# A change to a kernel

A Trainium2 kernel in Tile for eight cores. Each change is traced through the code before it is run; then its result is given, and at the end why.

## The inputs

From the reference program:

~~~python
kernel_name = 'mk_conv_seq_d2_conv_nchw96_r2_2b335a'
~~~

The reference program's inputs, by name, type and shape, before any split over the cores:

~~~text
x: bfloat16 [8, 48, 112, 112]
L0_conv_norm1_g: bfloat16 [48]
L0_conv_norm1_b: bfloat16 [48]
L0_conv_qkv_w: bfloat16 [48, 144]
L0_conv_qkv_b: bfloat16 [144]
L0_conv_proj_w: bfloat16 [48, 48]
L0_conv_proj_b: bfloat16 [48]
L0_conv_rel_bias_table: bfloat16 [169, 3]
L0_conv_norm2_g: bfloat16 [48]
L0_conv_norm2_b: bfloat16 [48]
L0_conv_fc1_w: bfloat16 [48, 192]
L0_conv_fc1_b: bfloat16 [192]
L0_conv_fc2_w: bfloat16 [192, 48]
L0_conv_fc2_b: bfloat16 [48]
L1_conv_dw_w: bfloat16 [48, 1, 7, 7]
L1_conv_dw_b: bfloat16 [48]
L1_conv_ln_g: bfloat16 [48]
L1_conv_ln_b: bfloat16 [48]
L1_conv_w1: bfloat16 [192, 48]
L1_conv_b1: bfloat16 [192]
L1_conv_grn_g: bfloat16 [192]
L1_conv_grn_b: bfloat16 [192]
L1_conv_w2: bfloat16 [48, 192]
L1_conv_b2: bfloat16 [48]
~~~

## The kernel

This version passes the check below.

~~~python
import numpy as np
import ml_dtypes
from contextlib import ExitStack
from concourse import mybir, bass
from concourse.ap import AP
from concourse.libnrt import PhysicalAddress, get_dma_mask_from_physical, logical_to_physical_core_id
BF = mybir.dt.bfloat16
F32 = mybir.dt.float32
ALU = mybir.AluOpType
ACTF = mybir.ActivationFunctionType
NB = ml_dtypes.bfloat16
HW = 12544
HALF = 6272
P = 112
def input_shard_spec():
    return {"x": (("core_a", "core_b", "hbm"), None, None, None)}
def _consts():
    c = {}
    c["ident"] = np.eye(128, dtype=NB)
    fl = np.zeros((128, 128), NB)
    for o in (0, 64):
        for m in range(49):
            fl[48 - m, o + m] = 1
    c["flip"] = fl
    cb = np.zeros((112, 112), np.float32)
    for o in (0, 64):
        cb[o:o + 48, o:o + 48] = np.eye(48) - 1.0 / 48
    c["cblk"] = cb
    du = np.zeros((48, 112), NB)
    du[:, 0:48] = np.eye(48)
    du[:, 64:112] = np.eye(48)
    c["dupI"] = du
    s48 = np.zeros((1, 112), NB)
    s48[0, 48] = 1
    c["sel48"] = s48
    mk = np.zeros((112, 2), np.float32)
    mk[0:49, 0] = 1
    mk[48, 1] = 1
    mk[64:112, 1] = 1
    c["mab"] = mk
    hi = np.zeros((112, 2), NB)
    hi[0:48, 0] = 1
    hi[64:112, 1] = 1
    c["halfind"] = hi
    hm = np.zeros((112, 3), np.float32)
    for o in (0, 64):
        for h in range(3):
            hm[o + 16 * h:o + 16 * h + 16, h] = 1
    c["hmask"] = hm
    om = np.zeros((128, 3, 128), NB)
    for r0 in (0, 64):
        for h in range(3):
            om[r0:r0 + 49, h, r0 + 16 * h:r0 + 16 * h + 16] = 1
        om[r0:r0 + 49, 0, r0 + 48:r0 + 64] = 1
    c["onesm"] = om
    big = np.zeros((42, 14, 120), NB)
    for ho in range(14):
        for cc in range(6):
            for dy in range(7):
                big[cc * 7 + dy, ho, cc * 20 + ho + dy] = 1
    c["big"] = big
    dm = np.zeros((42, 6), np.float32)
    for cc in range(6):
        dm[cc * 7:cc * 7 + 7, cc] = 1
    c["dmask"] = dm
    ds = np.zeros((128, 128), np.float32)
    for p in range(128):
        ds[p % 64, p] = 1
        ds[p % 64 + 64, p] = 1
    c["dupsel"] = ds
    c["ones"] = np.ones((128, 128), np.float32)
    packs = {}
    for name, keys, dt in (("pb", ("ident", "halfind", "dupI", "sel48", "flip", "onesm"), NB), ("pf", ("cblk", "hmask", "mab", "dmask", "dupsel", "ones"), np.float32)):
        w, offs = 0, {}
        for k in keys:
            offs[k] = (w, c[k].shape)
            w += int(np.prod(c[k].shape[1:]))
        t = np.zeros((128, w), dt)
        for k in keys:
            o, sh = offs[k]
            t[0:sh[0], o:o + int(np.prod(sh[1:]))] = c[k].reshape(sh[0], -1)
        packs[name] = (t, offs)
    packs["big"] = (c["big"].reshape(42, -1), None)
    z = np.zeros((48, HALF), NB)
    z[47] = 1
    packs["zeros"] = (z, None)
    return packs
    return c
def kernel(tc, ins, outs):
    nc = tc.nc
    ctx = ExitStack()
    with ctx:
        _body(tc, nc, ctx, ins, outs)
def _body(tc, nc, ctx, ins, outs):
    ctx.enter_context(nc.allow_non_contiguous_dma(reason="small parameter layouts"))
    ctx.enter_context(nc.allow_low_precision(reason="bf16 activations"))
    PK = _consts()
    C = {k: nc.inline_tensor(v[0], name="c_" + k) for k, v in PK.items()}
    main = ctx.enter_context(tc.tile_pool(name="main", bufs=1))
    xf = ins["x"][:, :, :, :].rearrange("b c h w -> (b c) (h w)")
    nc.scalar.preload_act_table_set("natural_log_exp_and_others")
    def mt(shape, dt, name):
        return main.tile(shape, dt, name=name)
    def col(ap):
        return ap.rearrange("(c o) -> c o", o=1)
    xs = mt([128, HALF], BF, "xs")
    cpb = mt([128, PK["pb"][0].shape[1]], BF, "cpb")
    nc.scalar.dma_start(out=cpb[:], in_=C["pb"][:, :])
    def xload(a, b):
        nc.sync.dma_start(out=xs[0:48, a * 112:b * 112], in_=xf[:, (3 + a) * 112:(3 + b) * 112])
        if b < 56:
            nc.sync.dma_start(out=xs[64:112, a * 112:b * 112], in_=xf[:, (59 + a) * 112:(59 + b) * 112])
        else:
            nc.sync.dma_start(out=xs[64:112, a * 112:53 * 112], in_=xf[:, (59 + a) * 112:112 * 112])
            nc.sync.dma_start(out=xs[64:112, 53 * 112:HALF], in_=xf[:, 0:336])
    xload(49, 56)
    cpf = mt([128, PK["pf"][0].shape[1]], F32, "cpf")
    def const(pk, t, key):
        o, sh = PK[pk][1][key]
        v = t[0:sh[0], o:o + int(np.prod(sh[1:]))]
        return v.rearrange("p (a b) -> p a b", a=sh[1]) if len(sh) == 3 else v
    halfind, ident, dupI, sel48, flip, onesm = (const("pb", cpb, k) for k in ("halfind", "ident", "dupI", "sel48", "flip", "onesm"))
    cblk, hmask, mab, dmask, dupsel, ones = (const("pf", cpf, k) for k in ("cblk", "hmask", "mab", "dmask", "dupsel", "ones"))
    V = mt([48, 16], BF, "V")
    nc.vector.memset(V[:], 0.0)
    vcol = {}
    def vload(src, name, eng=nc.scalar):
        i = len(vcol)
        vcol[name] = i
        eng.dma_start(out=V[:, i:i + 1], in_=col(src))
    def wload(src, n, name, eng=nc.scalar):
        t = mt([48, n], BF, name)
        eng.dma_start(out=t[:], in_=src)
        return t
    wraw = wload(ins["L0_conv_qkv_w"][:, :], 144, "wraw")
    nc.scalar.dma_start(out=cpf[:], in_=C["pf"][:, :])
    nc.scalar.dma_start(out=xs[48:49, :], in_=C["zeros"][47:48, :])
    nc.scalar.dma_start(out=xs[49:64, :], in_=C["zeros"][0:15, :])
    vload(ins["L0_conv_norm1_g"][:], "g1", nc.sync)
    vload(ins["L0_conv_norm1_b"][:], "b1", nc.sync)
    brow = mt([1, 3, 192], BF, "brow")
    nc.sync.dma_start(out=brow[:, 0, 0:144], in_=ins["L0_conv_qkv_b"][:].rearrange("(o n) -> o n", o=1))
    xload(0, 7)
    vload(ins["L0_conv_qkv_b"][96:144], "bv", nc.sync)
    vload(ins["L0_conv_proj_b"][:], "pb", nc.sync)
    wpr = wload(ins["L0_conv_proj_w"][:, :], 48, "wpr", nc.sync)
    for a in (7, 21, 35):
        xload(a, a + 14)
    biasT = mt([49, 147], BF, "biasT")
    tabT = nc.dram_tensor("tabT", [3, 169], BF)
    nc.gpsimd.dma_start(out=tabT[:, :], in_=ins["L0_conv_rel_bias_table"][:, :].rearrange("k h -> h k"))
    x1 = mt([128, HALF], BF, "x1")
    arena = mt([128, 24576], BF, "arena")
    xnw = arena[0:P, 0:6272].rearrange("p (w n) -> p w n", n=49)
    kb = [arena[0:P, 8192 + 2048 * i:10240 + 2048 * i].rearrange("p (w n) -> p w n", n=128) for i in range(2)]
    vb = [arena[:, 12288 + 6144 * i:18432 + 6144 * i].rearrange("p (w h n) -> p w h n", h=3, n=128) for i in range(2)]
    zt = mt([128, 1], BF, "zt")
    nc.vector.memset(zt[:], 0.0)
    nc.gpsimd.memset(arena[0:P, 8192:10240], 0.0)
    _bias_gather(nc, main, biasT, tabT)
    nc.gpsimd.memset(arena[0:P, 10240:12288], 0.0)
    nc.vector.memset(arena[:, 12288:18432], 0.0)
    nc.scalar.copy(arena[:, 18432:24576], AP(zt[:].tensor, zt[:].offset, [list(zt[:].ap[0]), [0, 6144]]))
    mhalf = mt([128, 14], F32, "mhalf")
    nc.gpsimd.memset(mhalf[:], -0.5)
    phalf = mt([128, 2], F32, "phalf")
    nc.gpsimd.memset(phalf[:], 0.5)
    late = ExitStack()
    mid = late.enter_context(tc.tile_pool(name="mid", bufs=1))
    work = late.enter_context(tc.tile_pool(name="work", bufs=2))
    PS = {}
    def ps1(tag="m"):
        return PS["a"].tile([128, 512], F32, name="ps_" + tag, tag=tag, bufs={"m": 4, "s": 2, "o": 2}[tag])
    def ps2():
        return ps1().rearrange("p (a b) -> p a b", a=1)
    PS["a"] = ctx.enter_context(tc.tile_pool(name="psa", bufs=1, space=bass.MemoryType.PSUM))
    def split2(ap):
        return ap.rearrange("p (a b) -> p a b", a=2)
    def vdup(names, tname):
        i, n = vcol[names[0]], len(names)
        pt = ps2()
        nc.tensor.matmul(pt[0:P, 0, 0:n], dupI, V[:, i:i + n], start=True, stop=True)
        t = mt([P, n], F32, tname)
        nc.vector.tensor_copy(t[:], pt[0:P, 0, 0:n])
        return {k: t[:, j:j + 1] for j, k in enumerate(names)}
    def vraw(name):
        return V[:, vcol[name]:vcol[name] + 1]
    def centered(w, g, n, name, b, k):
        bsel = mt([48, P], BF, name + "_bs")
        nc.vector.memset(bsel[:], 0.0)
        nc.vector.tensor_copy(bsel[:, 48:49], b)
        wg = mt([P, n], F32, name + "_wg")
        pd = ps2()
        nc.tensor.matmul(pd[0:P, 0, 0:n], dupI, w, start=True, stop=True)
        nc.vector.tensor_scalar(wg[:], pd[0:P, 0, 0:n], g, None, ALU.mult)
        pe = ps2()
        nc.tensor.matmul(pe[0:P, 0, 0:n], cblk, wg[:], start=True, stop=False)
        nc.tensor.matmul(pe[0:P, 0, 0:n], bsel[:], w, start=False, stop=False)
        nc.tensor.matmul(pe[0:P, 0, 0:n], sel48, brow[:, k, 0:n], start=False, stop=True)
        return pe
    def blk(name, m=128):
        t = mt([P, m], BF, name)
        nc.vector.memset(t[:], 0.0)
        return t
    def wbias(w_dup_ap, b, extra, name, mul=1.0):
        n = extra.shape[0]
        pt = ps2()
        m = w_dup_ap.shape[1]
        for o in range(0, 128, m):
            nc.tensor.matmul(pt[o:o + m, 0, 0:1], w_dup_ap, b, start=True, stop=True)
        o = mt([n, 1], F32, name)
        nc.vector.tensor_tensor(o[:], pt[0:n, 0, 0:1], extra, ALU.add)
        if mul != 1.0:
            nc.vector.tensor_scalar(o[:], o[:], mul, None, ALU.mult)
        return o
    VD = vdup(["g1", "b1", "bv", "pb"], "VD")
    pt = centered(wraw[:], VD["g1"], 144, "w1", vraw("b1"), 0)
    wq = blk("wq")
    wk = blk("wk")
    wv = blk("wv", 48)
    for o, k in ((0, 0), (64, 1)):
        s = slice(o, o + 48)
        nc.vector.tensor_scalar(wq[:, o:o + 48], pt[0:P, 0, 0:48], mab[:, k:k + 1], 0.25, ALU.mult, ALU.mult)
        nc.vector.tensor_copy(wk[s, o:o + 48], pt[s, 0, 48:96])
        nc.vector.tensor_copy(wv[s, :], pt[s, 0, 96:144])
    wp = blk("wp")
    pwp = ps2()
    nc.tensor.matmul(pwp[0:P, 0, 0:48], dupI, wpr[:], start=True, stop=True)
    for o in (0, 64):
        nc.vector.tensor_copy(wp[o:o + 48, o:o + 48], pwp[o:o + 48, 0, 0:48])
    ptv = ps2()
    nc.tensor.matmul(ptv[0:48, 0, 0:1], wraw[:, 96:144], vraw("b1"), start=True, stop=True)
    bv = mt([48, 1], BF, "bv")
    nc.vector.tensor_tensor(bv[:], ptv[0:48, 0, 0:1], VD["bv"][0:48, :], ALU.add)
    pb = wbias(wp[0:48, 0:64], bv[:], VD["pb"], "pb")
    expb = mt([128, 147], BF, "expb")
    def bias_prep():
        pbx = ps2()
        nc.tensor.matmul(pbx[:, 0, 0:147], flip[0:49, :], biasT[:], start=True, stop=True)
        nc.scalar.activation(expb[:], pbx[:, 0, 0:147], ACTF.Exp)
    counter = [0]
    def uid():
        counter[0] += 1
        return counter[0]
    def ln_sq(t, i):
        sqt = work.tile([P, 784], BF, name="sqt", bufs=3)
        nc.vector.tensor_tensor(sqt[:], t[0:P, 784 * i:784 * i + 784], t[0:P, 784 * i:784 * i + 784], ALU.mult)
        return sqt
    def ln_st(t, i, sqt):
        a = 784 * i
        pst = ps1()
        for j in range(7):
            m = 128 if j < 6 else 112
            nc.tensor.matmul(pst[0:m, 2 * j:2 * j + 2], t[0:P, a + 112 * j:a + 112 * j + m], halfind, start=True, stop=True)
            nc.tensor.matmul(pst[0:m, 14 + 2 * j:16 + 2 * j], sqt[:, 112 * j:112 * j + m], halfind, start=True, stop=True)
        return pst
    def ln_var(pst, eps):
        mm = work.tile([112, 14], F32, name="mm", bufs=4)
        nc.scalar.activation(mm[:], pst[0:112, 0:14], ACTF.Square, scale=1.0 / 48)
        var = work.tile([112, 14], F32, name="var", bufs=4)
        nc.vector.scalar_tensor_tensor(var[:], pst[0:112, 14:28], 1.0 / 48, mm[:], ALU.mult, ALU.subtract)
        nc.vector.tensor_scalar(var[:], var[:], 0.0, eps, ALU.max, ALU.add)
        return var
    def ln_rs(var, on_act):
        rs = mt([112, 14], BF, f"rs{uid()}")
        if on_act:
            nc.scalar.activation(var[:], var[:], ACTF.Ln)
            nc.scalar.activation(rs[:], var[:], ACTF.Exp, scale=-0.5)
        else:
            nc.gpsimd.tensor_tensor(rs[:], var[:], mhalf[0:112, :], ALU.pow)
        return rs
    rsbs = [mt([112, 14, 64], BF, f"rsb{k}") for k in range(3)]
    for r in rsbs:
        nc.gpsimd.memset(r[:], 0.0)
        nc.gpsimd.memset(r[:, 0:14:2, 48:49], 1.0)
    rcount = [0]
    def ln_x(rs):
        r = rsbs[rcount[0] % 3]
        rcount[0] += 1
        nc.gpsimd.tensor_copy(r[:, :, 0:48], rep(rs[:], 2, 48))
        return r
    def ln_rows(out, rsb, r0, nr):
        for j in range(nr):
            nc.tensor.matmul(out[:, 112 * j:112 * j + 112], rsb[:, 2 * (r0 + j):2 * (r0 + j) + 2, :].rearrange("p a b -> p (a b)"),
                             ident[0:112, 0:112], start=True, stop=True)
    wdw = mt([42, 8, 7], BF, "wdw")
    nc.sync.dma_start(out=wdw[:], in_=ins["L1_conv_dw_w"][:, :, :, :].rearrange("(g c) o y x -> (c o y) g x", c=6))
    bigc = mid.tile([42, 14, 120], BF, name="bigc")
    nc.sync.dma_start(out=bigc[:], in_=C["big"][:, :].rearrange("p (a b) -> p a b", a=14))
    wsel = mid.tile([42, 6, 8, 7], BF, name="wsel")
    dwbf = mt([84, 8], F32, "dwbf")
    def wsel_prep():
        for cc in range(6):
            nc.vector.tensor_scalar(wsel[:, cc, :, :], wdw[:], dmask[:, cc:cc + 1], None, ALU.mult)
        nc.vector.tensor_copy(dwbf[:], dwb[:])
    Tw = mid.tile([120, 56, 84], BF, name="Tw")
    def tw_prep(ho, eng):
        pt = ps1()
        nc.tensor.matmul(pt[0:120, 0:336], bigc[:, ho, :], wsel[:].rearrange("p c g x -> p (c g x)"), start=True, stop=True)
        dst = Tw[:].rearrange("p k (c o) -> p c k o", c=6)[:, :, :, ho]
        eng(dst, pt[0:120, 0:336].rearrange("p (c k) -> p c k", c=6))
    dwb = mt([84, 8], BF, "dwb")
    _load_dwb(nc, dwb, ins["L1_conv_dw_b"])
    def mlp_in(w, g, b, k, name):
        pt = centered(w, g, 192, name, b, k)
        wc = mt([P, 3, 128], BF, name + "_c")
        for T in range(2):
            nc.vector.tensor_scalar(wc[:, T, :], pt[0:P, 0, 0:128], mab[:, T:T + 1], None, ALU.mult)
            nc.vector.tensor_scalar(wc[:, 2, 64 * T:64 * T + 64], pt[0:P, 0, 128:192], mab[:, T:T + 1], None, ALU.mult)
        return wc
    def load_fb(src, name, eng=nc.sync):
        a = mt([128, 1], BF, name + "a")
        b = mt([128, 1], BF, name + "b")
        eng.dma_start(out=a[:], in_=col(src[0:128]))
        s2 = src[128:192]
        eng.dma_start(out=b[0:64, :], in_=col(s2))
        eng.dma_start(out=b[64:128, :], in_=col(s2))
        return a[:], b[:]
    w1r = wload(ins["L0_conv_fc1_w"][:, :], 192, "w1r", nc.sync)
    vload(ins["L0_conv_norm2_g"][:], "g2", nc.sync)
    vload(ins["L0_conv_norm2_b"][:], "b2", nc.sync)
    vload(ins["L0_conv_fc2_b"][:], "fb2", nc.sync)
    nc.sync.dma_start(out=brow[:, 1, :], in_=ins["L0_conv_fc1_b"][:].rearrange("(o n) -> o n", o=1))
    w2a = mt([128, 3, 128], BF, "w2a")
    nc.vector.memset(w2a[:], 0.0)
    nc.sync.dma_start(out=w2a[:, 0, 0:48], in_=ins["L0_conv_fc2_w"][0:128, :])
    nc.sync.dma_start(out=w2a[:, 1, 64:112], in_=ins["L0_conv_fc2_w"][0:128, :])
    nc.sync.dma_start(out=w2a[0:64, 2, 0:48], in_=ins["L0_conv_fc2_w"][128:192, :])
    nc.sync.dma_start(out=w2a[64:128, 2, 64:112], in_=ins["L0_conv_fc2_w"][128:192, :])
    L = {}
    def w_prep1():
        vd = vdup(["g2", "b2", "fb2"], "VD2")
        L[0] = mlp_in(w1r[:], vd["g2"], vraw("b2"), 1, "m0")
        L["fb2"] = vd["fb2"]
    w1n = mt([128, 2, 48], BF, "w1n")
    nc.sync.dma_start(out=w1n[:, 0, :], in_=ins["L1_conv_w1"][0:128, :])
    nc.sync.dma_start(out=w1n[0:64, 1, :], in_=ins["L1_conv_w1"][128:192, :])
    w1t = mt([48, 192], BF, "w1t")
    vload(ins["L1_conv_ln_g"][:], "lg", nc.sync)
    vload(ins["L1_conv_ln_b"][:], "lb", nc.sync)
    vload(ins["L1_conv_b2"][:], "cb2", nc.sync)
    nc.sync.dma_start(out=brow[:, 2, :], in_=ins["L1_conv_b1"][:].rearrange("(o n) -> o n", o=1))
    u01 = mt([128, 48], BF, "u01")
    u2 = mt([128, 48], BF, "u2")
    w2n = mt([48, 192], BF, "w2n")
    nc.sync.dma_start(out=w2n[:], in_=ins["L1_conv_w2"][:, :])
    gga, ggb = load_fb(ins["L1_conv_grn_g"], "gg", nc.sync)
    gba, gbb = load_fb(ins["L1_conv_grn_b"], "gb", nc.sync)
    def w_prep2():
        ptt = ps2()
        nc.tensor.matmul(ptt[0:48, 0, 0:128], w1n[:, 0, :], ident, start=True, stop=True)
        nc.tensor.matmul(ptt[0:48, 0, 128:192], w1n[0:64, 1, :], ident[0:64, 0:64], start=True, stop=True)
        nc.vector.tensor_copy(w1t[:], ptt[0:48, 0, 0:192])
        L["vd3"] = vdup(["lg", "lb", "cb2"], "VD3")
        L[1] = mlp_in(w1t[:], L["vd3"]["lg"], vraw("lb"), 2, "m1")
    v2a = mt([128, 3, 128], BF, "v2a")
    nc.vector.memset(v2a[:], 0.0)
    upad = mt([128, 2, 64], BF, "upad")
    nc.vector.memset(upad[:], 0.0)
    ob = mt([P, 1], F32, "ob")
    ggf = mt([128, 2], F32, "ggf")
    def w_prep3():
        ptu = ps2()
        nc.tensor.matmul(ptu[:, 0, 0:48], w2n[:, 0:128], ident[0:48, 0:48], start=True, stop=True)
        for o in (0, 64):
            nc.tensor.matmul(ptu[o:o + 64, 0, 48:96], w2n[:, 128:192], ident[0:48, 0:48], start=True, stop=True)
        nc.vector.tensor_copy(u01[:], ptu[:, 0, 0:48])
        nc.vector.tensor_copy(u2[:], ptu[:, 0, 48:96])
        nc.vector.tensor_copy(upad[:, 0, 0:48], u01[:])
        nc.vector.tensor_copy(upad[0:64, 1, 0:48], u2[0:64, :])
        pb2 = ps2()
        for o in (0, 64):
            nc.tensor.matmul(pb2[o:o + 64, 0, 0:1], upad[:, 0, :], gba, start=True, stop=False)
            nc.tensor.matmul(pb2[o:o + 64, 0, 0:1], upad[:, 1, :], gbb, start=False, stop=True)
        nc.vector.tensor_tensor(ob[:], pb2[0:P, 0, 0:1], L["vd3"]["cb2"], ALU.add)
        nc.vector.tensor_copy(ggf[:, 0:1], gga)
        nc.vector.tensor_copy(ggf[:, 1:2], ggb)
    st = [dict() for _ in range(8)]
    ORD = (7, 0, 1, 2, 3, 4, 5, 6)
    def a_sq(p):
        st[p]["sq"] = ln_sq(xs, ORD[p])
    def a_st(p):
        st[p]["pst"] = ln_st(xs, ORD[p], st[p]["sq"])
    def a_var(p):
        st[p]["var"] = ln_var(st[p]["pst"], 1e-5)
    def a_rs(p):
        st[p]["rsb"] = ln_x(ln_rs(st[p]["var"], True))
    def a_apply(p):
        i = ORD[p]
        w0 = 16 * i
        for ra, nr in ((0, 4), (4, 3)):
            bc = ps1()
            ln_rows(bc, st[p]["rsb"], ra, nr)
            xin = xs[0:P, (7 * i + ra) * 112:(7 * i + ra + nr) * 112].rearrange("p (r w) -> p r w", r=nr)
            bin_ = bc[0:P, 0:nr * 112].rearrange("p (r w) -> p r w", r=nr)
            dst = xnw[:, w0:w0 + 16, 7 * ra:7 * ra + 7 * nr].rearrange("p j (r c) -> p r j c", c=7)
            nc.vector.tensor_tensor(dst[:, :, 0:15, :], xin[:, :, 3:108].rearrange("p r (j c) -> p r j c", c=7),
                                    bin_[:, :, 3:108].rearrange("p r (j c) -> p r j c", c=7), ALU.mult)
            nc.vector.tensor_tensor(dst[:, :, 15, 0:4], xin[:, :, 108:112], bin_[:, :, 108:112], ALU.mult)
            nc.vector.tensor_tensor(dst[:, :, 15, 4:7], xin[:, :, 0:3], bin_[:, :, 0:3], ALU.mult)
    def a_q(p):
        i = ORD[p]
        w0 = 16 * i
        q = st[p]["q"] = work.tile([P, 784], BF, name="q")
        for s in range(2):
            pq = ps1()
            nc.tensor.matmul(pq[:, 0:392], wq[:], xnw[:, w0 + 8 * s:w0 + 8 * s + 8, :], start=True, stop=True)
            st[p]["pq", s] = pq
    def a_qe(p):
        for s in range(2):
            nc.scalar.copy(st[p]["q"][:, 392 * s:392 * s + 392], st[p]["pq", s][0:P, 0:392])
    def a_qm(p):
        qm = st[p]["qm"] = work.tile([P, 3, 784], BF, name="qm")
        for h in range(3):
            nc.vector.tensor_scalar(qm[:, h, :], st[p]["q"][:], hmask[:, h:h + 1], None, ALU.mult)
    def a_k(p):
        w0 = 16 * ORD[p]
        for s in range(2):
            pk = st[p]["pk", s] = ps1()
            nc.tensor.matmul(pk[:, 0:392], wk[:], xnw[:, w0 + 8 * s:w0 + 8 * s + 8, :], start=True, stop=True)
    def a_ke(p):
        for s in range(2):
            for o in (0, 64):
                nc.vector.tensor_copy(kb[p % 2][o:o + 48, 8 * s:8 * s + 8, o:o + 49],
                                      st[p]["pk", s][o:o + 48, 0:392].rearrange("p (j n) -> p j n", n=49))
    def a_v(p, s):
        i = ORD[p]
        pv = st[p]["pv", s] = [ps1(), ps1()]
        for j in range(8):
            for k, o in ((0, 0), (1, 64)):
                nc.tensor.matmul(pv[k][o:o + 49, 48 * j:48 * j + 48], xnw[o:o + 48, 16 * i + 8 * s + j, :], wv[o:o + 48, :], start=True, stop=True)
    def a_ve(p, s):
        pv = st[p]["pv", s]
        for k, o in ((0, 0), (1, 64)):
            srcp = pv[k][o:o + 49, 0:384].rearrange("p (j h d) -> p j h d", h=3, d=16)
            nc.scalar.copy(_diag(vb[p % 2], o, 49, 8 * s, 8, o), srcp)
    SG = ((0, 3), (3, 3), (6, 3), (9, 3), (12, 2), (14, 2))
    def a_s(p, g):
        i = ORD[p]
        if g == 0:
            st[p]["PR"] = work.tile([128, 16, 147], BF, name="PR")
            st[p]["PT"] = work.tile([128, 16, 147], BF, name="PT")
        PR, PT, qm = st[p]["PR"], st[p]["PT"], st[p]["qm"]
        for w0, n in SG[2 * g:2 * g + 2]:
            pss = ps1("s")
            for j in range(n):
                w = w0 + j
                nc.tensor.matmul(pss[:, 147 * j:147 * j + 147], kb[p % 2][:, w, :], qm[:, :, 49 * w:49 * w + 49], start=True, stop=True)
            nc.scalar.activation(PR[:, w0:w0 + n, :], pss[:, 0:147 * n], ACTF.Exp)
        w0, n = SG[2 * g][0], 2 * SG[2 * g][1]
        nc.gpsimd.tensor_tensor(PT[:, w0:w0 + n, :], PR[:, w0:w0 + n, :], rep(expb[:], 1, n), ALU.mult)
    def a_pv(p, s):
        i = ORD[p]
        PT = st[p]["PT"]
        po = st[p]["po", s] = ps1("o")
        for j in range(8):
            w = 8 * s + j
            for h in range(3):
                nc.tensor.matmul(po[:, 49 * j:49 * j + 49], vb[p % 2][:, w, h, :], PT[:, w, 49 * h:49 * h + 49], start=(h == 0), stop=(h == 2))
    def a_sum(p, s):
        i = ORD[p]
        PT = st[p]["PT"]
        if s == 0:
            st[p]["at"] = work.tile([P, 784], BF, name="at")
        psm = ps1()
        for h in range(3):
            nc.tensor.matmul(psm[:, 0:392], onesm[:, h, :], PT[:, 8 * s:8 * s + 8, 49 * h:49 * h + 49], start=(h == 0), stop=(h == 2))
        st[p]["psm", s] = psm
    def a_rcp(p, s):
        psm = st[p]["psm", s]
        lnv = work.tile([P, 392], F32, name="lnv")
        nc.scalar.activation(lnv[:], psm[0:P, 0:392], ACTF.Ln)
        rcp = st[p]["rcp", s] = work.tile([P, 392], BF, name="rcp")
        st[p]["exp"] = nc.scalar.activation(rcp[:], lnv[:], ACTF.Exp, scale=-1.0)
    def a_at(p, s):
        nc.vector.tensor_tensor(st[p]["at"][:, 392 * s:392 * s + 392], st[p]["po", s][0:P, 0:392], st[p]["rcp", s][:], ALU.mult)
    def a_proj(p):
        i = ORD[p]
        at4 = st[p]["at"][:].rearrange("p (j r c) -> p r j c", r=7, c=7)
        r0 = 7 * i
        for ra, rb in ((0, 4), (4, 7)):
            nr = rb - ra
            pp = ps1()
            pv3 = pp[:, 0:112 * nr].rearrange("p (r w) -> p r w", r=nr)
            nc.tensor.matmul(pv3[:, :, 3:108], wp[:], at4[:, ra:rb, 0:15, :], start=True, stop=True)
            nc.tensor.matmul(pv3[:, :, 108:112], wp[:], at4[:, ra:rb, 15, 0:4], start=True, stop=True)
            nc.tensor.matmul(pv3[:, :, 0:3], wp[:], at4[:, ra:rb, 15, 4:7], start=True, stop=True)
            cs = slice((r0 + ra) * 112, (r0 + rb) * 112)
            nc.vector.scalar_tensor_tensor(x1[0:P, cs], pp[0:P, 0:112 * nr], pb[:], xs[0:P, cs], ALU.add, ALU.add)
    def a_sq2(p):
        st[p]["sq2"] = ln_sq(x1, ORD[p])
    def a_st2(p):
        st[p]["pst2"] = ln_st(x1, ORD[p], st[p]["sq2"])
    def a_var2(p):
        st[p]["var2"] = ln_var(st[p]["pst2"], 1e-5)
    def a_rs2(p):
        m1[ORD[p]]["rs"] = ln_rs(st[p]["var2"], p < 6)
    m1 = [dict() for _ in range(8)]
    def run(f, p, *a):
        if 0 <= p < 8:
            f(p, *a)
    E = mybir.EngineType
    CE = {E.PE, E.Activation, E.DVE, E.Pool}
    with ExitStack():
        a_sq(0)
        a_st(0)
        a_var(0)
        a_rs(0)
        a_sq(1)
        a_st(1)
        a_apply(0)
        a_var(1)
        a_rs(1)
        a_sq(2)
        a_q(0)
        a_k(0)
        a_qe(0)
        a_qm(0)
        a_ke(0)
        a_st(2)
        a_apply(1)
        a_var(2)
        a_rs(2)
        a_sq(3)
        a_v(0, 0)
        wsel_prep()
        bias_prep()
        for t in range(0, 11):
            run(a_at, t - 2, 1)
            run(a_s, t, 0)
            run(a_proj, t - 2)
            run(a_pv, t - 1, 0)
            run(a_sum, t - 1, 0)
            run(a_q, t + 1)
            run(a_rcp, t - 1, 0)
            run(a_qe, t + 1)
            run(a_s, t, 1)
            run(a_qm, t + 1)
            run(a_st, t + 3)
            if t:
                run(a_v, t, 0)
            run(a_var, t + 3)
            run(a_ve, t, 0)
            run(a_rs, t + 3)
            run(a_pv, t - 1, 1)
            run(a_k, t + 1)
            run(a_ke, t + 1)
            run(a_at, t - 1, 0)
            run(a_s, t, 2)
            run(a_sum, t - 1, 1)
            run(a_rcp, t - 1, 1)
            run(a_st2, t - 3)
            run(a_var2, t - 3)
            run(a_v, t, 1)
            run(a_ve, t, 1)
            run(a_rs2, t - 3)
            run(a_apply, t + 2)
            run(a_sq, t + 4)
            run(a_sq2, t - 2)
            if t in (2, 3, 4):
                (w_prep1, w_prep2, w_prep3)[t - 2]()
            for ho in range(2 * t, min(2 * t + 2, 14)):
                tw_prep(ho, nc.scalar.copy if ho % 2 else nc.vector.tensor_copy)
    def ln_b(xn, t, i, rs):
        a = 784 * i
        for s, r0, nr in ((0, 0, 4), (1, 4, 3)):
            bc = ps1()
            ln_rows(bc, rs, r0, nr)
            n = 112 * nr
            nc.vector.tensor_tensor(xn[:, 448 * s:448 * s + n], t[0:P, a + 448 * s:a + 448 * s + n], bc[0:P, 0:n], ALU.mult)
    def fc1(xn, wc, T, s, write):
        ph = ps1("so"[(T + s) % 2])
        nc.tensor.matmul(ph[:, 0:392], wc[:, T, :], xn[:, 392 * s:392 * s + 392], start=True, stop=True)
        write(T, s, ph)
    def fc2(h, s, ws):
        pf = ps1()
        for T in range(3):
            nc.tensor.matmul(pf[:, 0:392], ws[:, T, :], h(T, s), start=(T == 0), stop=(T == 2))
        return pf
    xd = nc.dram_tensor("xd", [8, 48, 20, 112], BF)
    yd = nc.dram_tensor("yd", [8, 48, 14, 112], BF)
    z3 = AP(C["zeros"][:, :].tensor, 0, [[336, 48], [112, 3], [1, 112]])
    nc.sync.dma_start(out=xd[0, :, 0:3, :], in_=z3)
    nc.sync.dma_start(out=xd[7, :, 17:20, :], in_=z3)
    cin = mid.tile([120, 8, 8, 118], BF, name="cin")
    nc.gpsimd.memset(cin[:, :, :, 0:3], 0.0)
    nc.gpsimd.memset(cin[:, :, :, 115:118], 0.0)
    def xpieces(b):
        if b == 0:
            return ((3, 64, 53, 3), (6, 0, 0, 14))
        if b < 4:
            return ((0, 0, 14 * b - 6, 20),)
        if b == 4:
            return ((0, 0, 50, 6), (6, 64, 0, 14))
        if b < 7:
            return ((0, 64, 14 * (b - 4) - 6, 20),)
        return ((0, 64, 36, 17),)
    def m1_x(i):
        m1[i]["rsb"] = ln_x(m1[i]["rs"])
    def m1_b(i):
        m1[i]["xn"] = work.tile([P, 784], BF, name="xn", bufs=3)
        ln_b(m1[i]["xn"], x1, i, m1[i]["rsb"])
    def m1_w(i):
        def wr(T, s, ph):
            if s == 0:
                m1[i][T] = work.tile([128, 2, 392], BF, name=f"h{T}")
            nc.scalar.activation(m1[i][T][:, s, :], ph[:, 0:392], ACTF.Gelu)
        return wr
    def m1_f(i, T, s):
        fc1(m1[i]["xn"], L[0], T, s, m1_w(i))
    def m1_o(i):
        for s in range(2):
            pf = fc2(lambda T, s: m1[i][T][:, s, :], s, w2a)
            xx = x1[0:P, 784 * i + 392 * s:784 * i + 392 * s + 392]
            nc.vector.scalar_tensor_tensor(xx, pf[0:P, 0:392], L["fb2"], xx, ALU.add, ALU.add)
    y = xs
    def conv_in(st):
        for b in (st, st + 4):
            for r, p0, rr, n in xpieces(b):
                nc.sync.dma_start(out=xd[b, :, r:r + n, :].rearrange("c r w -> c (r w)"), in_=x1[p0:p0 + 48, rr * 112:(rr + n) * 112])
        for b in (st, st + 4):
            nc.sync.dma_start(out=cin[:, b, :, 3:115], in_=xd[b].rearrange("(g c) r w -> (c r) g w", g=8))
    ycs = {}
    def conv_mm(st, gq):
        if gq == 0:
            ycs[st] = work.tile([84, 2, 8, 112], BF, name="yc")
        yc = ycs[st]
        pc = ps1()
        for gg in range(2):
            g = 2 * gq + gg
            for dx in range(7):
                nc.tensor.matmul(pc[0:84, 224 * gg:224 * gg + 224], Tw[:, g * 7 + dx, :], cin[:, st:st + 5:4, g, dx:dx + 112], start=(dx == 0), stop=(dx == 6))
        for gg in range(2):
            g = 2 * gq + gg
            nc.vector.tensor_scalar(yc[:, :, g, :], pc[0:84, 224 * gg:224 * gg + 224].rearrange("p (b w) -> p b w", b=2), dwbf[:, g:g + 1], None, ALU.add)
    def conv_out(st):
        yc = ycs[st]
        for k, b in enumerate((st, st + 4)):
            nc.sync.dma_start(out=yd[b].rearrange("(g c) r w -> (c r) g w", g=8), in_=yc[:, k, :, :])
        for b in (st, st + 4):
            if b == 0:
                pcs = ((0, 3, 64, 53), (3, 14, 0, 0))
            elif b < 4:
                pcs = ((0, 14, 0, 14 * b - 3),)
            elif b == 4:
                pcs = ((0, 3, 0, 53), (3, 14, 64, 0))
            else:
                pcs = ((0, 14, 64, 14 * (b - 4) - 3),)
            for a, e, p0, rr in pcs:
                nc.sync.dma_start(out=y[p0:p0 + 48, rr * 112:(rr + e - a) * 112], in_=yd[b, :, a:e, :].rearrange("c r w -> c (r w)"))
    Y = arena[:, 0:18816].rearrange("p (t b n) -> p t b n", t=3, n=784)
    acc = mt([128, 3, 8], F32, "acc")
    m2 = [dict() for _ in range(8)]
    def m2_ln(i):
        m2[i]["rs"] = ln_rs(ln_var(ln_st(y, i, ln_sq(y, i)), 1e-6), False)
    def m2_x(i):
        m2[i]["rsb"] = ln_x(m2[i]["rs"])
    def m2_b(i):
        m2[i]["xn"] = work.tile([P, 784], BF, name="xn", bufs=3)
        ln_b(m2[i]["xn"], y, i, m2[i]["rsb"])
    def m2_w(i):
        def wr(T, s, ph):
            yt = Y[:, T, i, :]
            nc.scalar.activation(yt[:, 392 * s:392 * s + 392], ph[:, 0:392], ACTF.Gelu)
        return wr
    def m2_s(i, T):
        yt = Y[:, T, i, :]
        junk = work.tile([128, 784], BF, name="junk")
        if T == 2:
            nc.scalar.activation(junk[:], yt, ACTF.Square, accum_out=acc[:, T, i:i + 1])
        else:
            nc.vector.tensor_tensor_reduce(out=junk[:], in0=yt, in1=yt, scale=1.0, scalar=0.0, op0=ALU.mult, op1=ALU.add, accum_out=acc[:, T, i:i + 1])
    def m2_f(i, T, s):
        fc1(m2[i]["xn"], L[1], T, s, m2_w(i))
    def m2_F(i, between=()):
        for T in range(3):
            m2_f(i, T, 0)
            m2_f(i, T, 1)
            if T < len(between):
                between[T]()
        for T in range(3):
            m2_s(i, T)
    with tc.manual_schedule(engines={E.SP}):
        B = list(ORD)
        m1_x(B[0])
        m1_x(B[1])
        m1_b(B[0])
        for t in range(9):
            if t < 8:
                with tc.issue_after(st[7]["exp"].ins) if t == 0 else ExitStack():
                    m1_f(B[t], 0, 0)
                m1_f(B[t], 0, 1)
                if t + 2 < 8:
                    m1_x(B[t + 2])
                m1_f(B[t], 1, 0)
                m1_f(B[t], 1, 1)
                if t + 1 < 8:
                    m1_b(B[t + 1])
                m1_f(B[t], 2, 0)
                m1_f(B[t], 2, 1)
            if t:
                m1_o(B[t - 1])
            if t in (4, 5, 7, 8):
                conv_in({4: 0, 5: 1, 7: 2, 8: 3}[t])
            for q in {6: (0,), 7: (1, 2), 8: (3,)}.get(t, ()):
                conv_mm(0, q)
        conv_out(0)
        for q in range(4):
            conv_mm(1, q)
        conv_out(1)
        conv_mm(2, 0)
        m2_ln(0)
        conv_mm(2, 1)
        conv_mm(2, 2)
        m2_x(0)
        conv_mm(2, 3)
        conv_out(2)
        m2_b(0)
        conv_mm(3, 0)
        m2_ln(1)
        m2_f(0, 0, 0)
        m2_f(0, 0, 1)
        conv_mm(3, 1)
        m2_ln(2)
        m2_f(0, 1, 0)
        m2_f(0, 1, 1)
        m2_s(0, 0)
        m2_x(1)
        conv_mm(3, 2)
        m2_f(0, 2, 0)
        m2_f(0, 2, 1)
        m2_b(1)
        conv_mm(3, 3)
        conv_out(3)
        m2_x(2)
        m2_s(0, 1)
        m2_s(0, 2)
        m2_ln(3)
        m2_F(1, (lambda: m2_b(2), lambda: m2_x(3)))
        m2_ln(4)
        m2_F(2, (lambda: m2_b(3), lambda: m2_x(4)))
        m2_ln(5)
        m2_F(3, (lambda: m2_b(4), lambda: m2_x(5)))
        m2_ln(6)
        m2_F(4, (lambda: m2_b(5), lambda: m2_x(6)))
        m2_ln(7)
        m2_F(5, (lambda: m2_b(6), lambda: m2_x(7)))
        m2_F(6, (lambda: m2_b(7),))
        m2_F(7)
    ss = mt([128, 3], F32, "ss")
    nc.vector.tensor_reduce(ss[:], acc[:], mybir.AxisListType.X, ALU.add)
    gx = mt([128, 2], F32, "gx")
    nc.vector.tensor_tensor(gx[:, 0:1], ss[:, 0:1], ss[:, 1:2], ALU.add)
    pg = ps2()
    nc.tensor.matmul(pg[:, 0, 0:1], dupsel, ss[:, 2:3], start=True, stop=True)
    nc.vector.tensor_copy(gx[:, 1:2], pg[:, 0, 0:1])
    nc.gpsimd.tensor_tensor(gx[:], gx[:], phalf[:], ALU.pow)
    gs = mt([128, 1], F32, "gs")
    nc.vector.tensor_scalar(gs[:], gx[:, 1:2], 0.5, None, ALU.mult)
    nc.vector.tensor_tensor(gs[:], gs[:], gx[:, 0:1], ALU.add)
    nc.tensor.matmul(pg[:, 0, 8:9], ones, gs[:], start=True, stop=True)
    rm = mt([128, 1], F32, "rm")
    nc.vector.tensor_scalar(rm[:], pg[:, 0, 8:9], 1.0 / 192, 1e-6, ALU.mult, ALU.add)
    nc.vector.reciprocal(rm[:], rm[:])
    nx = mt([128, 2], F32, "nx")
    nc.vector.tensor_scalar(nx[:], gx[:], rm[:], None, ALU.mult)
    nc.vector.tensor_tensor(nx[:], nx[:], ggf[:], ALU.mult)
    nc.vector.tensor_scalar(nx[:], nx[:], 1.0, None, ALU.add)
    nc.vector.tensor_scalar(v2a[:, 0, 0:48], u01[:], nx[:, 0:1], None, ALU.mult)
    nc.vector.tensor_scalar(v2a[:, 1, 64:112], u01[:], nx[:, 0:1], None, ALU.mult)
    nc.vector.tensor_scalar(v2a[0:64, 2, 0:48], u2[0:64, :], nx[0:64, 1:2], None, ALU.mult)
    nc.vector.tensor_scalar(v2a[64:128, 2, 64:112], u2[64:128, :], nx[64:128, 1:2], None, ALU.mult)
    res = xs
    for i in range(8):
        for s in range(2):
            pf = fc2(lambda T, s: Y[:, T, i, 392 * s:392 * s + 392], s, v2a)
            cs = slice(784 * i + 392 * s, 784 * i + 392 * s + 392)
            nc.vector.scalar_tensor_tensor(res[0:P, cs], pf[0:P, 0:392], ob[:], x1[0:P, cs], ALU.add, ALU.add)
    late.close()
    rpool = ctx.enter_context(tc.tile_pool(name="rpool", bufs=1, reuse_waits="tile"))
    recv = rpool.tile([112, 7, HALF], BF, name="recv")
    of = outs[0][:, :, :, :].rearrange("b c h w -> b c (h w)")
    PIECES = (((0, 0, 14, 3), (64, 0, 14, 59)), ((0, 14, 14, 17), (64, 14, 14, 73)),
              ((0, 28, 14, 31), (64, 28, 14, 87)), ((0, 42, 14, 45), (64, 42, 11, 101), (64, 53, 3, 0)))
    nbits = 0
    for r in range(1, 8):
        m = get_dma_mask_from_physical(logical_to_physical_core_id(r, 0, trn_type="TRN2"), logical_to_physical_core_id(0, 0, trn_type="TRN2"))
        nbits += bin(m).count("1")
    with tc.collective(replica_groups=[list(range(8))], shared_outs=[recv[:]], sems=4) as cc:
        for arm in tc.SwitchCoreId([E.Pool, E.SP, E.Activation], n=128):
            rank = arm.logical % 8
            if rank == 0:
                for pcs in PIECES:
                    for e, (p0, rr, n, o) in enumerate(pcs):
                        (nc.sync if e % 2 else nc.scalar).dma_start(out=of[0, :, o * 112:(o + n) * 112], in_=res[p0:p0 + 48, rr * 112:(rr + n) * 112])
                cc.wait_entry_barrier(synchronizes=[recv[:]])
                for k, pcs in enumerate(PIECES):
                    cc.wait_inc(cc.sems[k], nbits * len(pcs), acquire=[recv[p0:p0 + 48, :, rr * 112:(rr + n) * 112] for p0, rr, n, o in pcs])
                    for e, (p0, rr, n, o) in enumerate(pcs):
                        (nc.sync if e % 2 else nc.scalar).dma_start(out=of[1:8, :, o * 112:(o + n) * 112].rearrange("r c n -> c r n"), in_=recv[p0:p0 + 48, :, rr * 112:(rr + n) * 112])
                continue
            ps_ = int(arm) % 128
            pd = logical_to_physical_core_id(arm.logical - rank, arm.node_id_4, trn_type="TRN2")
            mask = get_dma_mask_from_physical(ps_, pd)
            pa = PhysicalAddress.from_phys(pd)
            for k, pcs in enumerate(PIECES):
                for p0, rr, n, o in pcs:
                    cc.remote_dma(recv[p0:p0 + 48, rank - 1, rr * 112:(rr + n) * 112], res[p0:p0 + 48, rr * 112:(rr + n) * 112], remote_sem=cc.sems[k], pid=pa.pnc, routing_id=pa.rid, dma_engine_mask=mask)
def rep(ap, axis, n):
    dims = [list(d) for d in ap.ap]
    dims.insert(axis, [0, n])
    return AP(ap.tensor, ap.offset, dims)
def _diag(t, p0, np_, w0, npairs, o):
    b = t[p0:p0 + np_, w0:w0 + npairs, 0, o:o + 16]
    return AP(b.tensor, b.offset, [list(b.ap[0]), [384, npairs], [144, 3], [1, 16]])
def _bias_gather(nc, main, biasT, tabT):
    t1 = main.tile([7, 39, 7], BF, name="bt1")
    base = tabT[:, :]
    nc.sync.dma_start(out=t1[:], in_=AP(base.tensor, 0, [[1, 7], [13, 39], [1, 7]]))
    t1v = t1[:].rearrange("p (h a) x -> p h (a x)", h=3)
    for my in range(7):
        nc.sync.dma_start(out=biasT[7 * my:7 * my + 7, :].rearrange("p (h n) -> p h n", h=3), in_=t1v[:, :, 7 * my:7 * my + 49])
def _load_dwb(nc, dwb, src):
    base = src[:]
    for cc in range(6):
        nc.sync.dma_start(out=dwb[14 * cc:14 * cc + 14, :], in_=AP(base.tensor, cc, [[0, 14], [6, 8]]))
~~~

## The check

Each version is built for the chip and then run in the instruction-level simulator with its race detector on. The run must end, and the outputs must be finite and agree with the reference within bounds. A version can fail by a data race, a semaphore race, a deadlock, NaN or inf, wrong values, a read of memory that it has not written, or a refusal by the build. The simulator fills memory that was never written with NaN and refuses most reads of bytes that still belong to an earlier tile. Tile gives a tile its slot at its first write; tiles of one tag take their slots in the order in which the code first writes them, while other ready work may be reordered; a deadlock over slots is found when the kernel is built.

## Change 1, to the kernel above

~~~diff
--- before.py
+++ after.py
@@ -11,6 +11,9 @@
 NB = ml_dtypes.bfloat16
 HW = 12544
 HALF = 6272
+BITS1 = 16256.0
+SUM_BITS = 7386.0
+BIAS_BITS = 3693.0
 P = 112
 def input_shard_spec():
     return {"x": (("core_a", "core_b", "hbm"), None, None, None)}
@@ -470,10 +473,10 @@
         psm = st[p]["psm", s]
         lnv = work.tile([P, 392], F32, name="lnv")
         nc.scalar.activation(lnv[:], psm[0:P, 0:392], ACTF.Ln)
-        rcp = st[p]["rcp", s] = work.tile([P, 392], BF, name="rcp")
-        st[p]["exp"] = nc.scalar.activation(rcp[:], lnv[:], ACTF.Exp, scale=-1.0)
+        rcp = st[p]["rcp", s] = arena[0:P, 784 * ORD[p] + 392 * s:784 * ORD[p] + 392 * s + 392]
+        st[p]["exp"] = nc.scalar.activation(rcp, lnv[:], ACTF.Exp, scale=-1.0)
     def a_at(p, s):
-        nc.vector.tensor_tensor(st[p]["at"][:, 392 * s:392 * s + 392], st[p]["po", s][0:P, 0:392], st[p]["rcp", s][:], ALU.mult)
+        nc.vector.tensor_tensor(st[p]["at"][:, 392 * s:392 * s + 392], st[p]["po", s][0:P, 0:392], st[p]["rcp", s], ALU.mult)
     def a_proj(p):
         i = ORD[p]
         at4 = st[p]["at"][:].rearrange("p (j r c) -> p r j c", r=7, c=7)
@@ -561,6 +564,104 @@
                 (w_prep1, w_prep2, w_prep3)[t - 2]()
             for ho in range(2 * t, min(2 * t + 2, 14)):
                 tw_prep(ho, nc.scalar.copy if ho % 2 else nc.vector.tensor_copy)
+    I16 = mybir.dt.int16
+    dev = mt([P, 784], I16, "dev")
+    def chk(i):
+        v = arena[0:P, 784 * i:784 * i + 784].bitcast(I16)
+        if i == 0:
+            nc.gpsimd.memset(dev[:], 0)
+        nc.gpsimd.scalar_tensor_tensor(dev[:], v, BITS1, dev[:], ALU.subtract, ALU.abs_max)
+    flag = mt([1, 1], mybir.dt.int32, "flag")
+    def chk_flag():
+        mx = mt([128, 2], F32, "chkm")
+        eb = mt([128, 147], F32, "chke")
+        nc.vector.memset(mx[:], 0.0)
+        nc.vector.tensor_reduce(mx[0:P, 0:1], dev[:], mybir.AxisListType.X, ALU.max)
+        nc.vector.tensor_scalar(eb[:], expb[:].bitcast(I16), BITS1, 0.0, ALU.subtract, ALU.abs_max)
+        nc.vector.tensor_reduce(mx[:, 1:2], eb[:], mybir.AxisListType.X, ALU.max)
+        nc.vector.tensor_scalar(mx[:, 0:1], mx[:, 0:1], SUM_BITS, None, ALU.is_gt)
+        nc.vector.tensor_scalar(mx[:, 1:2], mx[:, 1:2], BIAS_BITS, None, ALU.is_gt)
+        nc.vector.tensor_tensor(mx[:, 0:1], mx[:, 0:1], mx[:, 1:2], ALU.add)
+        pf = ps1()
+        nc.tensor.matmul(pf[0:1, 0:1], mx[:, 0:1], ones[:, 0:1], start=True, stop=True)
+        nc.vector.tensor_copy(flag[:], pf[0:1, 0:1])
+    def a_s_max(p, biasQ):
+        PT = st[p]["PT"] = work.tile([128, 16, 147], BF, name="PT")
+        for w in range(16):
+            pss = ps1("s")
+            for h in range(3):
+                nc.tensor.matmul(pss[0:49, 128 * h:128 * h + 128], st[p]["qm"][:, h, 49 * w:49 * w + 49], kb[p % 2][:, w, :], start=True, stop=True)
+            sc = work.tile([49, 6, 64], F32, name="sc", bufs=1)
+            nc.vector.tensor_tensor(sc[:], pss[0:49, 0:384].rearrange("p (a b) -> p a b", a=6), biasQ[:], ALU.add)
+            mx = work.tile([49, 12], F32, name="scm", bufs=1)
+            nc.vector.tensor_reduce(mx[:, 0:6], sc[:, :, 0:49], mybir.AxisListType.X, ALU.max)
+            nc.vector.tensor_tensor(sc[:, :, 0:49], sc[:, :, 0:49], rep(mx[:, 0:6], 2, 49), ALU.subtract)
+            nc.scalar.activation(sc[:, :, 0:49], sc[:, :, 0:49], ACTF.Exp)
+            nc.vector.tensor_reduce(mx[:, 6:12], sc[:, :, 0:49], mybir.AxisListType.X, ALU.add)
+            nc.vector.reciprocal(mx[:, 6:12], mx[:, 6:12])
+            pn = work.tile([49, 6, 64], BF, name="pn", bufs=1)
+            nc.vector.memset(pn[:], 0.0)
+            nc.vector.tensor_tensor(pn[:, :, 0:49], sc[:, :, 0:49], rep(mx[:, 6:12], 2, 49), ALU.mult)
+            ptr = ps1("o")
+            for h in range(3):
+                nc.tensor.matmul(ptr[:, 49 * h:49 * h + 49], pn[:, 2 * h:2 * h + 2, :].rearrange("p a b -> p (a b)"), ident[0:49, 0:49], start=True, stop=True)
+            nc.vector.tensor_copy(PT[:, w, :], ptr[:, 0:147])
+    def fallback():
+        xload(0, 28)
+        xload(28, 56)
+        nc.gpsimd.memset(arena[0:P, 8192:12288], 0.0)
+        nc.vector.memset(arena[:, 12288:24576], 0.0)
+        bk = work.tile([128, 147], BF, name="bk", bufs=1)
+        pbx = ps1()
+        nc.tensor.matmul(pbx[:, 0:147], flip[0:49, :], biasT[:], start=True, stop=True)
+        nc.vector.tensor_copy(bk[:], pbx[:, 0:147])
+        biasQ = work.tile([49, 6, 64], F32, name="biasQ", bufs=1)
+        pbq = ps1()
+        for h in range(3):
+            nc.tensor.matmul(pbq[0:49, 128 * h:128 * h + 128], bk[:, 49 * h:49 * h + 49], ident, start=True, stop=True)
+        nc.vector.tensor_copy(biasQ[:], pbq[0:49, 0:384].rearrange("p (a b) -> p a b", a=6))
+        for p in range(8):
+            a_sq(p)
+            a_st(p)
+            a_var(p)
+            a_rs(p)
+            a_apply(p)
+            a_q(p)
+            a_qe(p)
+            a_qm(p)
+            a_k(p)
+            a_ke(p)
+            for s in range(2):
+                a_v(p, s)
+                a_ve(p, s)
+            a_s_max(p, biasQ)
+            for s in range(2):
+                a_pv(p, s)
+                a_sum(p, s)
+                a_rcp(p, s)
+                a_at(p, s)
+            a_proj(p)
+            a_sq2(p)
+            a_st2(p)
+            a_var2(p)
+            a_rs2(p)
+        for i in range(8):
+            m1_x(i)
+            m1_b(i)
+            for T in range(3):
+                for s in range(2):
+                    m1_f(i, T, s)
+            m1_o(i)
+        for k in range(4):
+            conv_in(k)
+            for q in range(4):
+                conv_mm(k, q)
+            conv_out(k)
+        for i in range(8):
+            m2_ln(i)
+            m2_x(i)
+            m2_b(i)
+            m2_F(i)
     def ln_b(xn, t, i, rs):
         a = 784 * i
         for s, r0, nr in ((0, 0, 4), (1, 4, 3)):
@@ -692,6 +793,7 @@
                 m1_f(B[t], 0, 1)
                 if t + 2 < 8:
                     m1_x(B[t + 2])
+                chk(B[t])
                 m1_f(B[t], 1, 0)
                 m1_f(B[t], 1, 1)
                 if t + 1 < 8:
@@ -705,6 +807,7 @@
             for q in {6: (0,), 7: (1, 2), 8: (3,)}.get(t, ()):
                 conv_mm(0, q)
         conv_out(0)
+        chk_flag()
         for q in range(4):
             conv_mm(1, q)
         conv_out(1)
@@ -747,6 +850,9 @@
         m2_F(5, (lambda: m2_b(6), lambda: m2_x(7)))
         m2_F(6, (lambda: m2_b(7),))
         m2_F(7)
+    unsafe = nc.values_load(flag[:], min_val=0, max_val=256)
+    with tc.If(unsafe > 0):
+        fallback()
     ss = mt([128, 3], F32, "ss")
     nc.vector.tensor_reduce(ss[:], acc[:], mybir.AxisListType.X, ALU.add)
     gx = mt([128, 2], F32, "gx")
~~~

### Trace

1. The diff, hunk by hunk.
   - Constants `BITS1`, `SUM_BITS` and `BIAS_BITS` are added.
   - `a_rcp` writes `rcp` into `arena[0:P, 784*ORD[p]+392*s ...]` instead of a `work` tile, and `a_at` reads that slice.
   - New functions: `chk` (tile `dev`, int16 [112, 784]), `chk_flag` (`chkm`, `chke`, one PSUM tile of tag m, `flag`), `a_s_max` and `fallback`.
   - `chk(B[t])` goes into the MLP loop and `chk_flag()` follows `conv_out(0)`.
   - After `m2_F(7)`, `values_load(flag)` feeds `tc.If(unsafe > 0)` around `fallback()`.

2. `rcp` in the arena. Does it land on live `xnw`? `xnw` is `arena[0:P, 0:6272]` with 49 elements per window, so tile i holds 784i to 784i+783, exactly the new slice.
   - Readers of tile ORD[p] are `a_q(p)` and `a_k(p)` at t = p-1 and `a_v(p, 0/1)` at t = p (for p=0 all but `a_v(0, 1)` come before the loop). `a_rcp(p, 0)` comes at t = p+1.
   - First trip: p=0 has i=7 and writes 5488..6271 at t=1, after `a_v(0,1)` at t=0. Middle: p=4, i=3, writes 2352..3135 at t=5. Last: p=7, i=6, writes 4704..5487 at t=8.
   - Every read precedes the write in program order on tracked arena bytes, so the write waits for it. `kb` starts at 8192 and is untouched. Closed.

3. Are all 112 partitions of the slice finite? `psm` rows r0+48..r0+63 get head 0's sum through `om[r0:r0+49, 0, r0+48:r0+64] = 1`, so Ln receives a positive value there. 392+392 elements fill each slice before `chk` reads all 784.

4. Later owner of those bytes: `Y[:, 0, i, :]` is `arena[:, 784*i ...]`. `m2_f(0, 0, 0)` writes 0..391 long after `chk(0)` in program order, and the dependency is on the same tile. Closed.

5. Who writes `dev` before its first read? The lines are `if i == 0: nc.gpsimd.memset(dev[:], 0)` and then `nc.gpsimd.scalar_tensor_tensor(dev[:], v, BITS1, dev[:], ALU.subtract, ALU.abs_max)`, whose second tensor input is `dev` itself.
   - The call is `chk(B[t])` with `B = list(ORD)` and `ORD = (7, 0, 1, 2, 3, 4, 5, 6)`.
   - t=0: B[0]=7, so i=7. The test `i == 0` is false and no memset is issued. The operation reads `dev[0:112, 0:784]`. `dev` comes from `mt([P, 784], I16, "dev")`, and no earlier line writes it.
   - t=1: B[1]=0, the memset runs now, and the result of tile 7 is discarded.
   - t=4: i=3, accumulates. t=7: i=6, accumulates.
   - Could the memset be moved in front of the t=0 operation? It writes bytes that the t=0 operation reads and writes, so it is ordered after it in program order. Nothing closes this: the first access to `dev` reads 1568 bytes per partition that the kernel never wrote.

6. Does the damage stay hidden? The t=1 memset does clear `dev`, so the flag's value would not carry it. The read of unwritten bytes itself still happens in every run, ahead of any branch, and the check lists such a read as a failure.

7. `chk_flag`, with the memset from t=1 in place. `mx` is memset whole; rows 0..111 of column 0 and all rows of column 1 are then reduced. 16256 is 0x3F80, the bits of bf16 1.0. 7386/128 is about 57.7 binades and 3693/128 about 28.9.
   - `expb` has all 128 rows: the columns that `flip` leaves zero give exp(0)=1, deviation 0. Ordinary inputs leave the flag 0.
   - The matmul is [128,1] by [128,1] into one fp32 cell, copied by VectorE to int32 SBUF. The Trainium skill's PSUM page allows VectorE reads of PSUM.
   - `chk` runs on GpSimd with operands only in SBUF, within that page's rule that GpSimd cannot touch PSUM.

8. `fallback` allocations. PSUM tags stay m 4, s 2, o 2, which is 8 banks. In sequence: `a_q` takes two m and `a_qe` reads them; `a_k` takes two and `a_ke` reads them; `a_v` takes two and `a_ve` reads them. `a_s_max` takes one s and one o per window, each read before the next pair of slots is needed. No cycle over slots.
   - `pss[0:49, 0:384]` and `pbq[0:49, 0:384]` fill 1536 of a bank's 2048 bytes, and reads stay inside that.

9. `fallback` data. `xload(0, 28)` and `xload(28, 56)` refill rows 0..47 and 64..111 of `xs`; rows 48..63 were never overwritten, since `y` is written at p0 to p0+47 with p0 of 0 or 64. `kb` and `vb` are zeroed again over 8192..24575. The zero borders in `xd` and `cin` persist. `a_rs2` refreshes `m1[ORD[p]]["rs"]` before `m1_x`. No unwritten source shows there.

10. SBUF space. Additions are about 1568 for `dev`, about 700 for the flag tiles, 24 more `rs` tiles at 32 bytes (768), and about 4200 in `work`, less about 1600 for the two freed `rcp` buffers: near 5.6 KB. A tally of the pools before the change gives about 193 KB, against the about 208 KiB that the Trainium skill's SBUF page calls usable. It fits with several KiB to spare.

11. Weighing. The arena reuse, flag arithmetic, branch body and space close. One fault remains: the first `chk` is for tile 7 while the initialising memset is tied to tile 0, so `dev` is read before any write on every schedule. The forecast is a failure by a read of never-written memory. The residual chance of passing is that an int16 read of filler bytes, wiped one trip later, escapes notice.

Verdict before the run: it reads memory that it has not written, or goes out of bounds (chance of passing: 10 in 100).

### Result

The version was refused by the build.

~~~text
ValueError: I-2288: Engine Pool is invalid for TensorScalarPtr instruction. Must be DVE. A scalar_tensor_tensor runs only on the Vector engine (DVE), and the compiler refuses the program. Use nc.vector.scalar_tensor_tensor
~~~

## Trying a fix

The build refuses a TensorScalarPtr instruction on engine Pool under I-2288 and says that it must be DVE. The line that change 1 added is `nc.gpsimd.scalar_tensor_tensor(dev[:], v, BITS1, dev[:], ALU.subtract, ALU.abs_max)` in `chk`; it is the only scalar_tensor_tensor on `nc.gpsimd` in the printed code. Step 7 tested only whether its operands lie in SBUF, not whether Pool has the operation. A repair has to issue the same arithmetic from VectorE, which keeps it one instruction. The fault of step 5 stands beside it: `chk(B[0])` has i=7, so `if i == 0` issues no memset before `dev` is read, and the memset at the second call wipes tile 7's result. The memset has to belong to `ORD[0]`, the first tile checked.

~~~diff
--- before.py
+++ after.py
@@ -569,7 +569,7 @@
     def chk(i):
         v = arena[0:P, 784 * i:784 * i + 784].bitcast(I16)
-        if i == 0:
+        if i == ORD[0]:
             nc.gpsimd.memset(dev[:], 0)
-        nc.gpsimd.scalar_tensor_tensor(dev[:], v, BITS1, dev[:], ALU.subtract, ALU.abs_max)
+        nc.vector.scalar_tensor_tensor(dev[:], v, BITS1, dev[:], ALU.subtract, ALU.abs_max)
     flag = mt([1, 1], mybir.dt.int32, "flag")
     def chk_flag():
~~~

VectorE is the engine that the message names, both inputs start at partition 0, and the memset now precedes all eight accumulations, so no first read is unwritten and tile 7 counts. No tile or byte is added. The flag stays at most 240, under `max_val=256`. The refusal may have hidden others: the int16 operands, `values_load`, or the long body of `tc.If` with its own tiles. Those risks are real but none shows as a definite fault. Chance of passing: 64 in 100.

The patched version stopped with an error in the simulator.

~~~text
concourse.bass_interp.WorkerFailure: Worker process crashed during simulation: 1 (exit code 1), 2 (exit code 1), 3 (exit code 1), 4 (exit code 1), 5 (exit code 1), 6 (exit code 1), 7 (exit code 1), 8 (exit code 1)
Worker 1 raised NotImplementedError: DVE TensorScalarPtr out=[dt.float32@chke_2721_set:[[147, 128], [1, 147]]] in=[dt.int16@expb_202_set:[[147, 128], [1, 147]], 16256, 0] op0=AluOpType.subtract reverse0=False op1=AluOpType.abs_max reverse1=False apply_transpose=False is_tensor_scalar_addr=False is_scalar_tensor_tensor=False is_tensor_tensor_scan=False negate_second_output=False  update:S[DVE_88]+=5 layer=timed_kernel: abs_max has no VectorE implementation on trn2 (neuron-cc rejects it); use GpSimd
(The other workers' errors are in this exception's `raised`, and on stderr.)
~~~

### A second try, on top of the first

The first try fell short: the build's Pool refusal is gone, but its cause missed that `ALU.abs_max` has no VectorE implementation. Worker 1 now names the DVE TensorScalarPtr with output `chke`, input int16 `expb`, 16256 and 0, subtract then abs_max; all eight workers crashed, and only this one's text is printed. That is `nc.vector.tensor_scalar(eb[:], ..., ALU.abs_max)` in `chk_flag`, added by change 1. It depends only on `expb`, so it can run before the `chk` calls. The `scalar_tensor_tensor` in `chk` asks VectorE for the same operation, and Pool was refused for it. Both need the absolute value without abs_max. `chk` can keep a largest and a smallest difference, folded once by a multiply by -1 and a max; `eb` needs the same fold.

~~~diff
--- before.py
+++ after.py
@@ -567,9 +567,12 @@
     I16 = mybir.dt.int16
     dev = mt([P, 784], I16, "dev")
+    devn = mt([P, 784], I16, "devn")
     def chk(i):
         v = arena[0:P, 784 * i:784 * i + 784].bitcast(I16)
         if i == ORD[0]:
             nc.gpsimd.memset(dev[:], 0)
-        nc.vector.scalar_tensor_tensor(dev[:], v, BITS1, dev[:], ALU.subtract, ALU.abs_max)
+            nc.gpsimd.memset(devn[:], 0)
+        nc.vector.scalar_tensor_tensor(dev[:], v, BITS1, dev[:], ALU.subtract, ALU.max)
+        nc.vector.scalar_tensor_tensor(devn[:], v, BITS1, devn[:], ALU.subtract, ALU.min)
     flag = mt([1, 1], mybir.dt.int32, "flag")
     def chk_flag():
@@ -577,6 +580,8 @@
         eb = mt([128, 147], F32, "chke")
         nc.vector.memset(mx[:], 0.0)
+        nc.vector.scalar_tensor_tensor(dev[:], devn[:], -1.0, dev[:], ALU.mult, ALU.max)
         nc.vector.tensor_reduce(mx[0:P, 0:1], dev[:], mybir.AxisListType.X, ALU.max)
-        nc.vector.tensor_scalar(eb[:], expb[:].bitcast(I16), BITS1, 0.0, ALU.subtract, ALU.abs_max)
+        nc.vector.tensor_scalar(eb[:], expb[:].bitcast(I16), BITS1, None, ALU.subtract)
+        nc.vector.scalar_tensor_tensor(eb[:], eb[:], -1.0, eb[:], ALU.mult, ALU.max)
         nc.vector.tensor_reduce(mx[:, 1:2], eb[:], mybir.AxisListType.X, ALU.max)
         nc.vector.tensor_scalar(mx[:, 0:1], mx[:, 0:1], SUM_BITS, None, ALU.is_gt)
~~~

No abs_max is left, and the folds give the same absolute values: for positive bf16 bits every difference lies within int16, at lowest -16256. Both trackers are zeroed at tile 7 before their first read. `devn` adds 1568 bytes per partition, inside the margin of step 10. The program now builds with the branch in it, so what remains is how the simulator takes int16 differences, the flag read on the engines, and ordering around the branch. Chance of passing: 77 in 100.

The patched version passed the check.

The passing run, made in the simulator and not on a chip, shows that the build accepts the operations and that no unwritten read was met on the path that ran. It does not show that `fallback` was entered, nor prove the `ORD[0]` or `eb` hunk alone. The patch cures the faults and keeps the test's limits; it gives up the running check on Pool. In the tries, "has to issue the same arithmetic from VectorE" is false: VectorE lacks abs_max. "Both need the absolute value without abs_max" is too strong: the message offers GpSimd for `abs_max`, and what Pool was refused for is the `scalar_tensor_tensor` instruction, so a different Pool instruction was left untried for both lines.

## Why change 1 failed

Two rules decide, both from the messages, and each couples an engine to what it is asked to do. A `scalar_tensor_tensor` runs only on the Vector engine, whatever its operands. The operation `abs_max` is not available on VectorE on trn2, whichever instruction carries it. The line in `chk` combined the two, so moving it to the other engine satisfied the first rule and broke the second. The line for `eb` in `chk_flag` broke the second from the start, hidden behind the refusal.

Before the change neither rule was touched: every `scalar_tensor_tensor` was on `nc.vector`, and `abs_max` appeared nowhere.

On a chip. The build refuses this version, so no program exists and nothing reaches a chip.

The trace in hindsight. Step 7 went wrong. It passed the operation with "`chk` runs on GpSimd with operands only in SBUF, within that page's rule that GpSimd cannot touch PSUM." That settles the memory only; it was assumed that Pool has this instruction. The code gave a warning: before the change, compute on `nc.gpsimd` is limited to `memset`, `tensor_copy` and `tensor_tensor`, while `ln_var`, `a_proj`, `m1_o` and the final residual loop use `nc.vector.scalar_tensor_tensor`. The same step followed the flag's arithmetic without asking whether VectorE has `abs_max`, new to this kernel.

Step 5's finding holds by the code, but the failing version never reached it, because the build comes first. Step 11 is wrong where it closes the flag arithmetic, says that one fault remains and forecasts a failure by an unwritten read: the instruction on Pool and `abs_max` on VectorE were faults too, and the first of them ended the build. In the patched version the memsets are tied to `ORD[0]` and precede every use.

To carry over. When a change puts a compute call on an engine, check three things separately: that the engine has the instruction, that it has each ALU operation named in it, and that the operands lie in legal memory. Here `scalar_tensor_tensor` is accepted only on the Vector engine, and `abs_max` is not implemented there, so changing the engine name alone could not mend the line.
